# Filler matmuls into a reserved PSUM bank in the first, second and fourth aggregation loops, with the accumulation banks renumbered

A Trainium2 kernel in raw Bass, reviewed for correctness before it was run.

## The reference

~~~python
import numpy as np
import jax
import jax.numpy as jnp
def _softmax(x, axis=-1):
    return jax.nn.softmax(x, axis=axis)
def _gelu(x):
    return jax.nn.gelu(x, approximate=True)
def _silu(x):
    return jax.nn.silu(x)
def _sigmoid(x):
    return jax.nn.sigmoid(x)
def _layernorm(x, axis=-1, eps=1e-05):
    m = jnp.mean(x, axis=axis, keepdims=True)
    v = jnp.var(x, axis=axis, keepdims=True)
    return (x - m) / jnp.sqrt(v + eps)
def _scatter_add(tgt, idx, src, axis=0):
    return tgt.at[idx].add(src)
def _segment_sum(src, seg, n):
    return jax.ops.segment_sum(src, seg, n)
kernel_name = 'mk_gnn_resnorm_d4_gnn_r16_adb50e'
def setup_inputs(seed: int=0):
    np.random.seed(seed)
    _w = jnp.asarray
    def _rec_inputs():
        import jax
        import jax.numpy as jnp
        _gk = jax.random.key(seed)
        x = -0.0003713 + 1 * jax.random.normal(jax.random.fold_in(_gk, 1), (3125, 256), jnp.float32)
        src = jax.random.randint(jax.random.fold_in(_gk, 2), (100000,), 0, 3125, jnp.int32)
        dst = jax.random.randint(jax.random.fold_in(_gk, 3), (100000,), 0, 3125, jnp.int32)
        _o = jnp.argsort(dst, stable=True)
        src = src[_o]
        dst = dst[_o]
        edge_attr_3 = -1.09012e-05 + 0.99985 * jax.random.normal(jax.random.fold_in(_gk, 12), (100000, 3), jnp.float32)
        edge_attr_4 = 0.000126197 + 0.999763 * jax.random.normal(jax.random.fold_in(_gk, 13), (100000, 4), jnp.float32)
        edge_attr_8 = jax.random.uniform(jax.random.fold_in(_gk, 14), (100000, 8), jnp.float32, 0.0, 1)
        edge_weight = jax.random.uniform(jax.random.fold_in(_gk, 16), (100000,), jnp.float32, 0.0, 0.999998)
        return (x, src, dst, edge_attr_3, edge_attr_4, edge_attr_8, edge_weight)
    x, src, dst, edge_attr_3, edge_attr_4, edge_attr_8, edge_weight = _rec_inputs()
    def _L0_gnn_setup():
        import jax, jax.numpy as jnp
        import numpy as np
        N_NODES = 3125
        N_EDGES = 18750
        D = 256
        EPS = 1e-12
        def _gcn_layer(x, W, b, src, dst, norm, n_nodes):
            xt = x @ W
            msg = xt[src] * norm[:, None]
            agg = jax.ops.segment_sum(msg, dst, num_segments=n_nodes)
            return jax.nn.relu(agg + b)
        key = jax.random.key(seed)
        ks = jax.random.split(key, 10)
        h5_all = jax.random.normal(ks[0], (N_NODES, D), dtype=jnp.float32)
        edge_index = jax.random.randint(ks[1], (2, N_EDGES), 0, N_NODES, dtype=jnp.int64)
        edge_weight = jax.random.uniform(ks[2], (N_EDGES,), dtype=jnp.float32)
        s = 1.0 / np.sqrt(D)
        W6 = jax.random.normal(ks[3], (D, D), dtype=jnp.float32) * s
        b6 = jnp.zeros((D,), dtype=jnp.float32)
        W7 = jax.random.normal(ks[4], (D, D), dtype=jnp.float32) * s
        b7 = jnp.zeros((D,), dtype=jnp.float32)
        Wp = jax.random.normal(ks[5], (D, D), dtype=jnp.float32) * s
        bp = jnp.zeros((D,), dtype=jnp.float32)
        return {'h5_all': h5_all, 'edge_index': edge_index, 'edge_weight': edge_weight, 'W6': W6, 'b6': b6, 'W7': W7, 'b7': b7, 'Wp': Wp, 'bp': bp}
    _L0_gnn_all = _L0_gnn_setup()
    _L0_gnn_in = {k: v for k, v in _L0_gnn_all.items() if k in ('W6', 'b6', 'W7', 'b7', 'Wp', 'bp')}
    del _L0_gnn_all
    def _L1_gnn_setup():
        import jax, jax.numpy as jnp
        import numpy as np
        N_NODES = 1250
        N_EDGES = 20000
        MUL = 64
        NUM_BASIS = 8
        INV_SQRT3 = 0.5773502691896258
        EPS = 1e-05
        key = jax.random.key(seed)
        k = jax.random.split(key, 16)
        return {'node_hiddens': jax.random.normal(k[0], (N_NODES, 4 * MUL), dtype=jnp.float32), 'edge_attr': jax.random.uniform(k[1], (N_EDGES, NUM_BASIS), dtype=jnp.float32), 'edge_sh': jax.random.normal(k[2], (N_EDGES, 4), dtype=jnp.float32), 'w1_s': jax.random.normal(k[3], (MUL, MUL), dtype=jnp.float32), 'w1_v': jax.random.normal(k[4], (MUL, MUL), dtype=jnp.float32), 'wsc_s': jax.random.normal(k[5], (MUL, MUL), dtype=jnp.float32), 'wsc_v': jax.random.normal(k[6], (MUL, MUL), dtype=jnp.float32), 'w2_s': jax.random.normal(k[7], (2 * MUL, MUL), dtype=jnp.float32), 'w2_v': jax.random.normal(k[8], (2 * MUL, MUL), dtype=jnp.float32), 'fc_w1': jax.random.normal(k[9], (NUM_BASIS, 64), dtype=jnp.float32), 'fc_w2': jax.random.normal(k[10], (64, 64), dtype=jnp.float32), 'fc_w3': jax.random.normal(k[11], (64, 4 * MUL), dtype=jnp.float32), 'g_s': jnp.ones((MUL,), dtype=jnp.float32), 'g_v': jnp.ones((MUL,), dtype=jnp.float32), 'edge_index': jax.random.randint(k[12], (2, N_EDGES), 0, N_NODES)}
    _L1_gnn_all = _L1_gnn_setup()
    _L1_gnn_in = {k: v for k, v in _L1_gnn_all.items() if k in ('w1_s', 'w1_v', 'wsc_s', 'wsc_v', 'w2_s', 'w2_v', 'fc_w1', 'fc_w2', 'fc_w3', 'g_s', 'g_v')}
    del _L1_gnn_all
    def _L2_gnn_setup():
        import jax, jax.numpy as jnp
        import numpy as np
        N = 3125
        E = 25000
        IN = 256
        H = 8
        D = 32
        EF = 3
        key = jax.random.key(seed)
        ks = jax.random.split(key, 8)
        x = jax.random.normal(ks[0], (N, IN), dtype=jnp.float32)
        edge_index = jax.random.randint(ks[1], (2, E), 0, N, dtype=jnp.int64)
        edge_attr = jax.random.normal(ks[2], (E, EF), dtype=jnp.float32)
        W = jax.random.normal(ks[3], (H * D, IN), dtype=jnp.float32) * np.float32(np.sqrt(2.0 / (IN + H * D)))
        a_src = jax.random.normal(ks[4], (H, D), dtype=jnp.float32) * np.float32(np.sqrt(2.0 / (H + D)))
        a_dst = jax.random.normal(ks[5], (H, D), dtype=jnp.float32) * np.float32(np.sqrt(2.0 / (H + D)))
        edge_W = jax.random.normal(ks[6], (H * D, EF), dtype=jnp.float32) * np.float32(np.sqrt(2.0 / (EF + H * D)))
        edge_b = jnp.zeros((H * D,), dtype=jnp.float32)
        bias = jnp.zeros((H * D,), dtype=jnp.float32)
        return {'x': x, 'W': W, 'a_src': a_src, 'a_dst': a_dst, 'edge_W': edge_W, 'edge_b': edge_b, 'bias': bias, 'edge_attr': edge_attr, 'edge_index': edge_index}
    _L2_gnn_all = _L2_gnn_setup()
    _L2_gnn_in = {k: v for k, v in _L2_gnn_all.items() if k in ('W', 'a_src', 'a_dst', 'edge_W', 'edge_b', 'bias')}
    del _L2_gnn_all
    def _L3_gnn_setup():
        import jax, jax.numpy as jnp
        import numpy as np
        N_NODES = 625
        N_EDGES = 20000
        D_IN = 256
        D_OUT = 256
        key = jax.random.key(seed)
        k1, k2, k3, k4, k5 = jax.random.split(key, 5)
        row = jax.random.randint(k1, (N_EDGES,), 0, N_NODES, dtype=jnp.int32)
        col = jax.random.randint(k2, (N_EDGES,), 0, N_NODES, dtype=jnp.int32)
        X = jax.random.normal(k3, (N_NODES, D_IN), dtype=jnp.float32)
        W = jax.random.normal(k4, (D_IN, D_OUT), dtype=jnp.float32) * (1.0 / np.sqrt(D_IN))
        b = jax.random.normal(k5, (D_OUT,), dtype=jnp.float32) * 0.01
        return {'row': row, 'col': col, 'X': X, 'W': W, 'b': b}
    _L3_gnn_all = _L3_gnn_setup()
    _L3_gnn_in = {k: v for k, v in _L3_gnn_all.items() if k in ('W', 'b')}
    del _L3_gnn_all
    return {'x': x, 'src': src, 'dst': dst, 'edge_attr_3': edge_attr_3, 'edge_attr_4': edge_attr_4, 'edge_attr_8': edge_attr_8, 'edge_weight': edge_weight, 'L0_gnn_W6': _L0_gnn_in['W6'], 'L0_gnn_b6': _L0_gnn_in['b6'], 'L0_gnn_W7': _L0_gnn_in['W7'], 'L0_gnn_b7': _L0_gnn_in['b7'], 'L0_gnn_Wp': _L0_gnn_in['Wp'], 'L0_gnn_bp': _L0_gnn_in['bp'], 'L1_gnn_w1_s': _L1_gnn_in['w1_s'], 'L1_gnn_w1_v': _L1_gnn_in['w1_v'], 'L1_gnn_wsc_s': _L1_gnn_in['wsc_s'], 'L1_gnn_wsc_v': _L1_gnn_in['wsc_v'], 'L1_gnn_w2_s': _L1_gnn_in['w2_s'], 'L1_gnn_w2_v': _L1_gnn_in['w2_v'], 'L1_gnn_fc_w1': _L1_gnn_in['fc_w1'], 'L1_gnn_fc_w2': _L1_gnn_in['fc_w2'], 'L1_gnn_fc_w3': _L1_gnn_in['fc_w3'], 'L1_gnn_g_s': _L1_gnn_in['g_s'], 'L1_gnn_g_v': _L1_gnn_in['g_v'], 'L2_gnn_W': _L2_gnn_in['W'], 'L2_gnn_a_src': _L2_gnn_in['a_src'], 'L2_gnn_a_dst': _L2_gnn_in['a_dst'], 'L2_gnn_edge_W': _L2_gnn_in['edge_W'], 'L2_gnn_edge_b': _L2_gnn_in['edge_b'], 'L2_gnn_bias': _L2_gnn_in['bias'], 'L3_gnn_W': _L3_gnn_in['W'], 'L3_gnn_b': _L3_gnn_in['b']}
def reference(x, src, dst, edge_attr_3, edge_attr_4, edge_attr_8, edge_weight, L0_gnn_W6, L0_gnn_b6, L0_gnn_W7, L0_gnn_b7, L0_gnn_Wp, L0_gnn_bp, L1_gnn_w1_s, L1_gnn_w1_v, L1_gnn_wsc_s, L1_gnn_wsc_v, L1_gnn_w2_s, L1_gnn_w2_v, L1_gnn_fc_w1, L1_gnn_fc_w2, L1_gnn_fc_w3, L1_gnn_g_s, L1_gnn_g_v, L2_gnn_W, L2_gnn_a_src, L2_gnn_a_dst, L2_gnn_edge_W, L2_gnn_edge_b, L2_gnn_bias, L3_gnn_W, L3_gnn_b):
    import jax
    import jax.numpy as jnp
    def _L0_gnn_ref(h5_all, edge_index, edge_weight, W6, b6, W7, b7, Wp, bp):
        import jax, jax.numpy as jnp
        import numpy as np
        N_NODES = 3125
        N_EDGES = 18750
        D = 256
        EPS = 1e-12
        def _gcn_layer(x, W, b, src, dst, norm, n_nodes):
            xt = x @ W
            msg = xt[src] * norm[:, None]
            agg = jax.ops.segment_sum(msg, dst, num_segments=n_nodes)
            return jax.nn.relu(agg + b)
        src, dst = (edge_index[0], edge_index[1])
        deg_out = jax.ops.segment_sum(edge_weight, src, num_segments=N_NODES)
        deg_in = jax.ops.segment_sum(edge_weight, dst, num_segments=N_NODES)
        norm = edge_weight * jax.lax.rsqrt(deg_out[src] * deg_in[dst] + EPS)
        h6 = _gcn_layer(h5_all, W6, b6, src, dst, norm, N_NODES)
        h7 = _gcn_layer(h6, W7, b7, src, dst, norm, N_NODES)
        out = h7 @ Wp + bp
        return out
    def _L1_gnn_ref(node_hiddens, edge_attr, edge_sh, w1_s, w1_v, wsc_s, wsc_v, w2_s, w2_v, fc_w1, fc_w2, fc_w3, g_s, g_v, edge_index):
        import jax, jax.numpy as jnp
        import numpy as np
        N_NODES = 1250
        N_EDGES = 20000
        MUL = 64
        NUM_BASIS = 8
        INV_SQRT3 = 0.5773502691896258
        EPS = 1e-05
        N = node_hiddens.shape[0]
        xs = node_hiddens[:, :MUL]
        xv = node_hiddens[:, MUL:].reshape(N, MUL, 3)
        h = jax.nn.silu(edge_attr @ fc_w1 * (1.0 / np.sqrt(float(NUM_BASIS))))
        h = jax.nn.silu(h @ fc_w2 * (1.0 / np.sqrt(64.0)))
        w = h @ fc_w3 * (1.0 / np.sqrt(64.0))
        wA, wB, wC, wD = jnp.split(w, 4, axis=1)
        inv = 1.0 / np.sqrt(float(MUL))
        sc_s = xs @ wsc_s * inv
        sc_v = jnp.einsum('nud,uv->nvd', xv, wsc_v) * inv
        ys = xs @ w1_s * inv
        yv = jnp.einsum('nud,uv->nvd', xv, w1_v) * inv
        src = edge_index[0]
        dst = edge_index[1]
        es = ys[dst]
        ev = yv[dst]
        sh0 = edge_sh[:, :1]
        sh1 = edge_sh[:, 1:]
        m0a = wA * es * sh0
        m0b = wD * jnp.einsum('eud,ed->eu', ev, sh1) * INV_SQRT3
        m1a = wB[:, :, None] * es[:, :, None] * sh1[:, None, :]
        m1b = wC[:, :, None] * ev * sh0[:, :, None]
        mid_s = jnp.concatenate([m0a, m0b], axis=1)
        mid_v = jnp.concatenate([m1a, m1b], axis=1)
        ns = jax.ops.segment_sum(mid_s, src, num_segments=N)
        nv = jax.ops.segment_sum(mid_v, src, num_segments=N)
        deg = jax.ops.segment_sum(jnp.ones((src.shape[0],), node_hiddens.dtype), src, num_segments=N)
        dn = jax.lax.rsqrt(jnp.maximum(deg, 1.0))
        ns = ns * dn[:, None]
        nv = nv * dn[:, None, None]
        inv2 = 1.0 / np.sqrt(2.0 * MUL)
        os_ = ns @ w2_s * inv2 + sc_s
        ov = jnp.einsum('nud,uv->nvd', nv, w2_v) * inv2 + sc_v
        os_ = os_ * jax.lax.rsqrt(jnp.mean(os_ * os_, axis=1, keepdims=True) + EPS) * g_s
        rms_v = jax.lax.rsqrt(jnp.mean(ov * ov, axis=(1, 2))[:, None, None] + EPS)
        ov = ov * rms_v * g_v[None, :, None]
        return jnp.concatenate([os_, ov.reshape(N, 3 * MUL)], axis=1)
    def _L2_gnn_ref(x, W, a_src, a_dst, edge_W, edge_b, bias, edge_attr, edge_index):
        import jax, jax.numpy as jnp
        import numpy as np
        N = 3125
        E = 25000
        IN = 256
        H = 8
        D = 32
        EF = 3
        n = x.shape[0]
        h = (x @ W.T).reshape(n, H, D)
        src, dst = (edge_index[0], edge_index[1])
        h_src = h[src]
        h_dst = h[dst]
        alpha = jnp.einsum('ehd,hd->eh', h_src, a_src) + jnp.einsum('ehd,hd->eh', h_dst, a_dst)
        enc = jax.nn.relu(edge_attr @ edge_W.T + edge_b).reshape(-1, H, D)
        alpha = alpha + jnp.sum(enc * h_dst, axis=-1)
        alpha = jnp.where(alpha >= 0, alpha, 0.2 * alpha)
        amax = jax.ops.segment_max(alpha, dst, num_segments=n)
        ex = jnp.exp(alpha - amax[dst])
        denom = jax.ops.segment_sum(ex, dst, num_segments=n)
        attn = ex / jnp.maximum(denom[dst], 1e-10)
        out = jax.ops.segment_sum(h_src * attn[..., None], dst, num_segments=n)
        return out.reshape(n, H * D) + bias
    def _L3_gnn_ref(row, col, X, W, b):
        import jax, jax.numpy as jnp
        import numpy as np
        N_NODES = 625
        N_EDGES = 20000
        D_IN = 256
        D_OUT = 256
        N = X.shape[0]
        E = row.shape[0]
        deg = 1.0 + jax.ops.segment_sum(jnp.ones((E,), X.dtype), col, num_segments=N)
        dinv = jax.lax.rsqrt(deg)
        XW = X @ W + b
        scaled = XW * dinv[:, None]
        msg = jax.ops.segment_sum(scaled[col], row, num_segments=N)
        out = (msg + scaled) * dinv[:, None]
        return out
    edge_index = jnp.stack([src, dst])
    x = _layernorm(x + _L0_gnn_ref(x, edge_index, edge_weight, L0_gnn_W6, L0_gnn_b6, L0_gnn_W7, L0_gnn_b7, L0_gnn_Wp, L0_gnn_bp), axis=-1)
    x = _layernorm(x + _L1_gnn_ref(x, edge_attr_8, edge_attr_4, L1_gnn_w1_s, L1_gnn_w1_v, L1_gnn_wsc_s, L1_gnn_wsc_v, L1_gnn_w2_s, L1_gnn_w2_v, L1_gnn_fc_w1, L1_gnn_fc_w2, L1_gnn_fc_w3, L1_gnn_g_s, L1_gnn_g_v, edge_index), axis=-1)
    x = _layernorm(x + _L2_gnn_ref(x, L2_gnn_W, L2_gnn_a_src, L2_gnn_a_dst, L2_gnn_edge_W, L2_gnn_edge_b, L2_gnn_bias, edge_attr_3, edge_index), axis=-1)
    x = _layernorm(x + _L3_gnn_ref(src, dst, x, L3_gnn_W, L3_gnn_b), axis=-1)
    return x
_drawn_inputs = setup_inputs
def setup_inputs(seed=0):
    import zlib
    import numpy as np
    out = dict(_drawn_inputs(seed))
    spreads = {'L0_gnn_b6': (0.0, 0.1),
     'L0_gnn_b7': (0.0, 0.1),
     'L0_gnn_bp': (0.0, 0.1),
     'L1_gnn_g_s': (1.0, 0.2),
     'L1_gnn_g_v': (1.0, 0.2),
     'L2_gnn_edge_b': (0.0, 0.1),
     'L2_gnn_bias': (0.0, 0.1)}
    factors = {'edge_weight': 4.645, 'L0_gnn_W6': 2.812, 'L3_gnn_b': 6.321}
    for name, (base, spread) in spreads.items():
        noise = np.random.default_rng([zlib.crc32(name.encode()), seed]).standard_normal(out[name].shape)
        drawn = base * np.exp(spread * noise) if base else spread * noise
        out[name] = jnp.asarray(drawn.astype(out[name].dtype))
    for name, factor in factors.items():
        out[name] = (out[name] * factor).astype(out[name].dtype)
    return out
~~~

## The kernel before

This version passed the check below.

Parts that the change does not touch are left out, as marked.

~~~python
from contextlib import ExitStack
import numpy as np
import concourse.bass as bass
from concourse import mybir
F32, I32, BF16 = mybir.dt.float32, mybir.dt.int32, mybir.dt.bfloat16
ALU, ACT, AX = mybir.AluOpType, mybir.ActivationFunctionType, mybir.AxisListType
def up(n, m):
    return -(-n // m) * m
P = 128
N, E, D = 3125, 100000, 256
NB = -(-N // P)
NPAD = NB * P
LAST = N - (NB - 1) * P
BJ = 16
EJ = up(-(-E // P), BJ)
EF = E - (P - 1) * EJ
PADS = EJ - EF
H, HD = 8, 32
MUL = 64
NCD = up((E + (P - 1) * NB) // P, 8)
GS = 2
NUS = up((E + (GS * P - 1) * NB) // (GS * P), 16)
NCS = NUS * GS
RD, RS = 8, 16
D_IDX, D_DL, D_W, D_EA, D_ONE, D_DST = 0, 1, 2, 3, 6, 7
NO_DST = 4095.0
S_IDX, S_SL, S_SH, S_EA = 0, 1, 2, 6
TW = D + H
BIG = float(2.0 ** 100)
# ... lines 30 to 55 left out
def program(nc, t, out):
    with ExitStack() as ctx:
        v, a, pe, g, sp = nc.vector, nc.scalar, nc.tensor, nc.gpsimd, nc.sync
        known = {}
        def signal(name):
            if name not in known:
                known[name] = Signal(ctx.enter_context(nc.semaphore(name)))
# ... lines 63 to 67 left out
        def slots(name, n):
            return Slots([ctx.enter_context(nc.semaphore(f"{name}{k}")) for k in range(n)])
        def dram(name, shape, dt=F32):
            return nc.dram_tensor(name, shape, dt, kind="Internal").ap()
        def sb(name, width, dt=F32, parts=P):
            return ctx.enter_context(nc.sbuf_tensor(name, [parts, width], dt))[:, :]
        ps = [ctx.enter_context(nc.psum_tensor(f"bank{i}", [P, 512], F32))[:, :] for i in range(8)]
# ... lines 75 to 83 left out
        JD, JS = up(NCD, P) // P, up(NUS, P) // P
        blk_d_dram, blk_s_dram = dram("blk_d_dram", (P, JD), I32), dram("blk_s_dram", (P, JS), I32)
        dl_dram, ea_dram = dram("dl_dram", (NCD, P), BF16), dram("ea_dram", (9, NCD, P), BF16)
        ident, iota = sb("ident", P), sb("iota", P)
        lane = sb("lane", 1)
        rec_d = sb("rec_d_sb", NCD * RD)
# ... lines 90 to 165 left out
        LW, HW = BJ * P // 2, (BJ * NB + 1) // 2
        WW = (BJ * 3 * NB + 1) // 2
# ... lines 168 to 174 left out
        QUARTERS = 4
        EH = EJ // QUARTERS
# ... lines 177 to 198 left out
        HT = BJ // 2
# ... lines 200 to 217 left out
        DIN = 9600
        NBATCH = EJ // BJ
        def prepare_pool():
            g.iota(iota, [[1, P]], base=0, channel_multiplier=0,
                   allow_small_or_imprecise_dtypes=True).then_inc(made.s, 1)
            g.iota(lane, [[0, 1]], base=0, channel_multiplier=1,
                   allow_small_or_imprecise_dtypes=True).then_inc(made.s, 1)
            g.memset(pad_s, 0.0).then_inc(made.s, 1)
            g.memset(pad_d, 0.0).then_inc(made.s, 1)
# ... lines 227 to 229 left out
            g.memset(pad_d.rearrange("p (c r) -> p c r", r=RD)[:, :, D_DST], NO_DST).then_inc(made.s, 1)
            g.iota(number_s, [[1, JS]], base=0, channel_multiplier=JS,
                   allow_small_or_imprecise_dtypes=True).then_inc(number_made.s, 1)
            g.iota(number_d, [[1, JD]], base=0, channel_multiplier=JD,
                   allow_small_or_imprecise_dtypes=True).then_inc(number_made.s, 1)
            g.wait_ge(prefilled.s, 32)
            g.wait_ge(attrs_staged.s, 4 * QUARTERS)
# ... lines 237 to 327 left out
        def start_tensor(k):
            pe.wait_ge(totals.s, k + 1)
            pe.matmul(ps[0][:, 4 * NB:5 * NB], before, nodes, start=True, stop=True)
            pe.matmul(ps[0][:, 5 * NB:6 * NB], ones, nodes, start=True, stop=True).then_inc(offsets_in.s, 1)
            pe.wait_ge(start_ready.s, k + 1)
        def rank_tensor(k, b):
# ... lines 334 to 346 left out
            pe.matmul(bank[:, 0:nk * NB].rearrange("p (j k) -> p j k", j=nk), ident, rows(carry, nk, NB),
                      start=True, stop=False)
            for q in range(BJ):
                ins = pe.matmul(bank[:, (q + 1) * NB:nk * NB].rearrange("p (j k) -> p j k", j=BJ - q),
# ... lines 351 to 357 left out
        def pick_tensor(k, b):
# ... lines 359 to 362 left out
            for half in range(2):
                pe.wait_ge(lanes_hot.s, 2 * at_b + half + 1)
                for q in range(half * HT, (half + 1) * HT):
                    ins = pe.matmul(ps[4][:, q * NB:(q + 1) * NB], lane_hot[half][:, q - half * HT, :],
                                    snap[at_b % 2][:, q, :], start=True, stop=True)
                ins.then_inc(picks_done.s, 1)
        def prepare_tensor():
# ... lines 370 to 430 left out
        def rows_vector(k, b, chunks):
# ... lines 432 to 444 left out
            if padded < BJ:
                n = BJ - padded
                then_v(v.tensor_scalar(place[:, 0:n], iota[:, 0:n], float(P * chunks + b * BJ + padded - EF), pad_lane,
                                       ALU.add, ALU.mult))
                then_v(v.tensor_tensor(place_hi[:, padded:BJ], place_hi[:, padded:BJ], place[:, 0:n], ALU.add))
# ... lines 450 to 459 left out
        def prepare_vector():
# ... lines 461 to 469 left out
            v.wait_ge(made.s, 2)
            v.tensor_scalar(ident, iota, lane[:, 0:1], None, ALU.is_equal)
            v.tensor_scalar(before, iota, lane[:, 0:1], None, ALU.is_gt)
            v.tensor_scalar(pad_lane, lane, float(P - 1), None, ALU.is_equal)
            v.tensor_scalar(ident_b, iota, lane[:, 0:1], None, ALU.is_equal)
            v.tensor_copy(iota_p, iota)
            then_v(v.tensor_scalar(lower_p, iota, lane[:, 0:1], None, ALU.is_lt))
            for k, (key, landed) in enumerate(((src_i, src_in), (dst_i, dst_in))):
                v.wait_ge(landed.s, 48)
# ... lines 479 to 534 left out
        RW = 16
# ... lines 536 to 552 left out
        NG = NCS // 8
# ... lines 554 to 591 left out
        def mlp_tensor():
            pe.wait_ge(deg_kept.s, 1)
            pe.wait_ge(fc_scaled.s, 1)
            for n in range(8 * NG + 14):
# ... lines 596 to 604 left out
                if c >= 0 and c % 8 == 0 and c // 8 < NG:
# ... lines 606 to 609 left out
                    for j in range(4):
                        ins = pe.matmul(ps[1][:, j * P:(j + 1) * P], fc1[:, j, :], rec_t[:, i % 2, :],
                                        start=True, stop=True)
                    ins.then_inc(first_done.s, 1)
                c = n - 10
                if c >= 0 and c % 8 == 0 and c // 8 < NG:
                    i = c // 8
                    pe.wait_ge(first_act.s, i + 1)
                    if i >= 1:
                        pe.wait_ge(second_act.s, i)
                    pe.matmul(ps[4], fc2, h1[:, i % 2, :], start=True, stop=True).then_inc(second_done.s, 1)
                c = n - 14
                if 0 <= c < NCS:
# ... lines 623 to 628 left out
                    pe.matmul(ps[5 + c % 3][:, 0:D], h2[half, i % 2, (k // 2) * P:(k // 2) * P + P],
                              fc3[half, :], start=True, stop=True).then_inc(third_done.s, 1)
            pe.wait_ge(deg_kept.s, 1)
            pe.wait_ge(second_act.s, NG)
# ... lines 633 to 716 left out
            sp.dma_start(buf, src).then_inc(weights_in.s, 16)
            weights_in.over(16)
        turned = cut(ring, 0, 1024, 4, 256)
        def linear_tensor(view, weight, width=D):
            for n in range(NB + 2):
                if n < NB:
                    if n >= 4:
                        pe.wait_ge(col_kept.s, col_kept.n(n - 3))
                    for k in range(2):
                        ins = pe.transpose(ps[n % 4][:, k * P:(k + 1) * P], view[:, n, k * P:(k + 1) * P], ident)
                    ins.then_inc(col_turned.s, 1)
                b = n - 2
                if b >= 0:
                    pe.wait_ge(col_kept.s, col_kept.n(b + 1))
                    if b >= 4:
                        pe.wait_ge(col_ended.s, col_ended.n(b - 3))
                    for k in range(2):
                        ins = pe.matmul(ps[4 + b % 4][:, 0:width], turned[:, b % 4, k * P:(k + 1) * P], weight[:, k, :],
                                        start=(k == 0), stop=(k == 1))
                    ins.then_inc(col_product.s, 1)
        def linear_keep(b):
            a.wait_ge(col_turned.s, col_turned.n(b + 1))
            if b >= 4:
                a.wait_ge(col_product.s, col_product.n(b - 3))
            a.copy(turned[:, b % 4, :], ps[b % 4][:, 0:D]).then_inc(col_kept.s, 1)
        def linear_scalar():
            for b in range(NB):
                linear_keep(b)
        def linear_over():
            for s in (col_turned, col_kept, col_product, col_ended):
                s.over(NB)
        def relu_bias_vector(view, bias):
            for b in range(NB):
                v.wait_ge(col_product.s, col_product.n(b + 1))
                v.tensor_tensor(view[:, b, :], ps[4 + b % 4][:, 0:D], bias, ALU.add).then_inc(col_ended.s, 1)
                v.wait_ge(col_ended.s, col_ended.n(b + 1))
                ins = v.tensor_scalar(view[:, b, :], view[:, b, :], 0.0, None, ALU.max)
            return ins
        x_zeroed, x_in, rec_in = signal("x_zeroed"), signal("x_in"), signal("rec_in")
        hot_made, din_picked, normed = signal("hot_made"), signal("din_picked"), signal("normed")
        norm_squared, norm_rooted = signal("norm_squared"), signal("norm_rooted")
        weighed, summed, added = signal("weighed"), signal("summed"), signal("added")
        RG = 24
        gathered = slots("gathered", RG)
        w6, w7, wp = (cut(wts, k * 512, 512, 2, D) for k in range(3))
        b6, b7, bp = (wts[:, 1536 + k * D:1536 + (k + 1) * D] for k in range(3))
        staged = cut(big, 0, NB * TW, NB, TW)
        acc0 = cut(acc, 0, NB * D, NB, D)
        xg = cut(big, NB * TW, RG * TW, RG, TW)
        onehot = cut(ring, 0, 1024, 8, P)
        dst_hot = [cut(ring, 1024 * (1 + k), 1024, 8, P) for k in range(3)]
        picked = cut(ring, 4096, 8 * P, 8, P)
        din_e, root = small[:, 0:8], small[:, 16:32]
        NT = up(NCD, P) // P
        row_parts = [acc[:, NB * D + k * 3 * NT * P // 2:NB * D + (k + 1) * 3 * NT * P // 2].bitcast(BF16)
                     .rearrange("p (s e) -> p s e", s=3) for k in range(2)]
        row_left = ring[:, 5120:5120 + NT * P]
        rows_turned, rows_split = signal("rows_turned"), signal("rows_split")
        rows_out = [signal(f"rows_out{k}") for k in range(2)]
        row_fields = (D_EA, D_EA + 1, D_EA + 2, D_DL)
        def last_chunk(g_i):
            return min(g_i * P, NCD - P)
        def rows_tensor():
            pe.wait_ge(rec_in.s, 16)
            for f, where in enumerate(row_fields):
                for g_i in range(NT):
                    c0 = last_chunk(g_i)
                    ins = pe.transpose(ps[2 * f + g_i // 4][:, g_i % 4 * P:(g_i % 4 + 1) * P],
                                       recd3[:, c0:c0 + P, where], ident)
                ins.then_inc(rows_turned.s, 1)
        def rows_vector_parts():
            for f in range(4):
                v.wait_ge(rows_turned.s, f + 1)
                if f >= 2:
                    v.wait_ge(rows_out[f % 2].s, 16 * 6)
                part = row_parts[f % 2]
                halves = ((0, 4 * P, ps[2 * f]), (4 * P, NT * P, ps[2 * f + 1]))
                for lo, hi, bank in halves:
                    ins = v.tensor_copy(part[:, 0, lo:hi], bank[:, 0:hi - lo])
                then_v(ins)
                if f < 3:
                    for lo, hi, bank in halves:
                        ins = v.tensor_tensor(row_left[:, lo:hi], bank[:, 0:hi - lo], part[:, 0, lo:hi], ALU.subtract)
                    then_v(ins)
                    then_v(v.tensor_copy(part[:, 1, :], row_left))
                    then_v(v.tensor_tensor(row_left, row_left, part[:, 1, :], ALU.subtract))
                    then_v(v.tensor_copy(part[:, 2, :], row_left))
# ... lines 804 to 829 left out
        def first_pool():
            g.wait_ge(table_out.s, table_out.n(0))
            g.wait_ge(rec_in.s, 16)
            for c in range(NCD):
                if c >= RG:
                    g.wait_ge(summed.s, summed.n(c - RG + 1))
                g.indirect_dma_start(
                    out=xg[:, c % RG, :], out_offset=None, in_=x_table,
                    in_offset=bass.IndirectOffsetOnAxis(ap=recd3i[:, c, D_IDX:D_IDX + 1], axis=0)
                ).then_inc(gathered.s(c, RG), 16)
        def first_vector():
            v.memset(x, 0.0).then_inc(x_zeroed.s, 1)
# ... lines 842 to 847 left out
            rows_vector_parts()
            v.wait_ge(din_in.s, 16)
            blk1, blk2 = Numbers(v, regs_v, blk_d_row, NB - 1), Numbers(v, regs_v2, blk_d_row, NB - 1)
            for n in range(NCD + 16):
                c = n - 2
                if 0 <= c < NCD and c % 8 == 0:
                    i = c // 8
                    if i >= 3:
                        v.wait_ge(weighed.s, weighed.n(8 * i - 16))
                    v.tensor_tensor(dst_hot[i % 3], rows(iota, 8, P), lanes(recd3[:, 8 * i:8 * i + 8, D_DL], 8, P),
                                    ALU.is_equal).then_inc(hot_made.s, 1)
                c = n - 3
                if 0 <= c < NCD:
                    i = c // 8
                    if c % 8 == 0:
                        v.wait_ge(hot_made.s, hot_made.n(i + 1))
                        if i >= 1:
                            v.wait_ge(din_picked.s, din_picked.n(i))
                    ins = v.tensor_tensor(picked[:, c % 8, :], dst_hot[i % 3][:, c % 8, :],
                                          acc[:, bass.ds(blk2.at(c) * P + DIN, P)], ALU.mult)
                    if c % 8 == 7:
                        then_v(ins)
                        v.tensor_reduce(din_e, picked, AX.X, ALU.add).then_inc(din_picked.s, 1)
                        v.wait_ge(din_picked.s, din_picked.n(i + 1))
                        for k in range(8 * i, 8 * i + 8):
                            v.wait_ge(gathered.s(k, RG), gathered.n(k, RG))
                        r0, at8 = (8 * i) % RG, root[:, 8 * (i % 2):8 * (i % 2) + 8]
                        then_v(v.tensor_tensor(at8, xg[:, r0:r0 + 8, D], din_e, ALU.mult))
                        v.tensor_scalar(at8, at8, EPS0, None, ALU.add).then_inc(norm_squared.s, 1)
                c = n - 4
                if 0 <= c < NCD and c % 8 == 7:
                    i = c // 8
                    at8 = root[:, 8 * (i % 2):8 * (i % 2) + 8]
                    v.wait_ge(norm_rooted.s, norm_rooted.n(i + 1))
                    then_v(v.reciprocal(at8, at8))
                    v.tensor_tensor(norm[:, 8 * i:8 * i + 8], at8, recd3[:, 8 * i:8 * i + 8, D_W],
                                    ALU.mult).then_inc(normed.s, 1)
                c = n - 16
                if c >= 0:
                    v.wait_ge(summed.s, summed.n(c + 1))
                    if c >= 1:
                        v.wait_ge(added.s, added.n(c))
                    here = acc[:, bass.ds(blk1.at(c) * D, D)]
                    v.tensor_tensor(here, here, ps[c % 8][:, 0:D], ALU.add).then_inc(added.s, 1)
        def first_scalar():
            for n in range(NCD + 12):
                c = n - 3
                if 0 <= c < NCD and c % 8 == 7:
                    i = c // 8
                    at8 = root[:, 8 * (i % 2):8 * (i % 2) + 8]
                    a.wait_ge(norm_squared.s, norm_squared.n(i + 1))
                    a.activation(at8, at8, ACT.Sqrt).then_inc(norm_rooted.s, 1)
                c = n - 12
                if c >= 0:
                    a.wait_ge(normed.s, normed.n(c // 8 + 1))
                    if c >= 8:
                        a.wait_ge(summed.s, summed.n(c - 7))
                    a.mul(onehot[:, c % 8, :], dst_hot[c // 8 % 3][:, c % 8, :],
                          norm[:, c:c + 1]).then_inc(weighed.s, 1)
        def first_tensor():
            rows_tensor()
            pe.wait_ge(rows_split.s, 4)
            for c in range(NCD):
                pe.wait_ge(gathered.s(c, RG), gathered.n(c, RG))
                pe.wait_ge(weighed.s, weighed.n(c + 1))
                if c >= 8:
                    pe.wait_ge(added.s, added.n(c - 7))
                pe.matmul(ps[c % 8][:, 0:D], onehot[:, c % 8, :], xg[:, c % RG, 0:D],
                          start=True, stop=True).then_inc(summed.s, 1)
        first_sync()
        first_pool()
        first_vector()
        first_scalar()
        first_tensor()
        gathered.over(NCD, RG)
        weighed.over(NCD)
        summed.over(NCD)
        added.over(NCD)
        meet()
        h6 = cut(big, 0, NB * D, NB, D)
        def h6_vector():
            v.wait_ge(weights_in.s, weights_in.n(0))
            relu_bias_vector(h6, b6).then_inc(table_ready.s, 1)
        pe.wait_ge(weights_in.s, weights_in.n(0))
        linear_tensor(acc0, w6)
        linear_scalar()
        h6_vector()
        linear_over()
        write_table(h6_table, h6)
        meet()
        R2 = 12
        hg = cut(ring, 0, R2 * D, R2, D)
        hot4 = cut(ring, R2 * D, 512, 4, P)
        def gather_pool(slot, table, index, count, ring_len):
            g.wait_ge(table_out.s, table_out.n(0))
            for c in range(count):
                if c >= ring_len:
                    g.wait_ge(summed.s, summed.n(c - ring_len + 1))
                g.indirect_dma_start(
                    out=slot[:, c % ring_len, :], out_offset=None, in_=table,
                    in_offset=bass.IndirectOffsetOnAxis(ap=index(c), axis=0)).then_inc(gathered.s(c, ring_len), 16)
        def second_vector():
            then_v(v.memset(acc0, 0.0))
            blk = Numbers(v, regs_v, blk_d_row, NB - 1)
            for n in range(NCD + 2):
                if n < NCD:
                    if n >= 4:
                        v.wait_ge(summed.s, summed.n(n - 3))
                    v.tensor_scalar(hot4[:, n % 4, :], iota, recd3[:, n, D_DL:D_DL + 1], norm[:, n:n + 1],
                                    ALU.is_equal, ALU.mult).then_inc(weighed.s, 1)
                c = n - 2
                if c >= 0:
                    v.wait_ge(summed.s, summed.n(c + 1))
                    if c >= 1:
                        v.wait_ge(added.s, added.n(c))
                    here = acc[:, bass.ds(blk.at(c) * D, D)]
                    v.tensor_tensor(here, here, ps[c % 8][:, 0:D], ALU.add).then_inc(added.s, 1)
        def second_tensor():
            for c in range(NCD):
                pe.wait_ge(gathered.s(c, R2), gathered.n(c, R2))
                pe.wait_ge(weighed.s, weighed.n(c + 1))
                if c >= 8:
                    pe.wait_ge(added.s, added.n(c - 7))
                pe.matmul(ps[c % 8][:, 0:D], hot4[:, c % 4, :], hg[:, c % R2, :],
                          start=True, stop=True).then_inc(summed.s, 1)
        gather_pool(hg, h6_table, lambda c: recd3i[:, c, D_IDX:D_IDX + 1], NCD, R2)
        second_vector()
        second_tensor()
        gathered.over(NCD, R2)
        weighed.over(NCD)
        summed.over(NCD)
        added.over(NCD)
        meet()
        h7 = h6
        linear_tensor(acc0, w7)
        linear_scalar()
        then_v(relu_bias_vector(h7, b7))
        linear_over()
        meet()
        def residual_vector():
            for b in range(NB):
                v.wait_ge(col_product.s, col_product.n(b + 1))
                v.tensor_tensor(x3[:, b, :], x3[:, b, :], ps[4 + b % 4][:, 0:D], ALU.add).then_inc(col_ended.s, 1)
                v.wait_ge(col_ended.s, col_ended.n(b + 1))
                ins = v.tensor_tensor(x3[:, b, :], x3[:, b, :], bp, ALU.add)
            then_v(ins)
        linear_tensor(h7, wp)
        linear_scalar()
        residual_vector()
        linear_over()
        layernorm_vector()
        root_scalar(rstd)
        meet()
        recs3 = cut(big, 0, NCS * RS, NCS, RS)
        w1 = wts[0:MUL, 0:2 * MUL]
        wsc = wts[0:MUL, 128:128 + 2 * MUL]
        w2 = wts[:, 256:256 + 2 * MUL]
        gain_s, gain_v = wts[:, 1280:1280 + MUL], wts[:, 1344:1344 + MUL]
        acc1 = cut(acc, 0, NB * 512, NB, 512)
        turned1 = cut(ring, 0, 1024, 2, 512)
        neg_sl = norm[:, 0:NCS]
        keys_kept = signal("keys_kept")
        def vector_parts(bank, b):
            for q in range(4):
                part = x3[:, b, 0:MUL] if q == 0 else x3[:, b, MUL + q - 1:4 * MUL:3]
                ins = pe.transpose(bank[0:MUL, q * P:(q + 1) * P], part, ident)
            return ins
        def parts_product(bank, at0, cols, weights):
            for q in range(4):
                w = weights[:, 0:MUL] if q == 0 else weights[:, MUL:2 * MUL]
                ins = pe.matmul(bank[:, at0 + q * MUL:at0 + (q + 1) * MUL], cols[0:MUL, q * P:(q + 1) * P], w,
                                start=True, stop=True)
            return ins
        def y_sync():
# ... lines 1022 to 1069 left out
        RY = 7
# ... lines 1071 to 1109 left out
        def third_scalar():
            a.wait_ge(keys_kept.s, 1)
            for n in range(NCS + 7):
# ... lines 1113 to 1123 left out
                if 0 <= c < NCS:
                    i, hot = c // 4, oh1[c // 4 % 2]
                    if c % 4 == 0 and i >= 2:
                        a.wait_ge(summed.s, summed.n(4 * i - 4))
                    ins = a.activation(hot[:, c % 4, :], iota, ACT.Abs, bias=neg_sl[:, c:c + 1])
                    if c % 4 == 3:
                        then_a(ins)
                        a.activation(hot, hot, ACT.Relu, bias=1.0, scale=-1.0).then_inc(hot_made.s, 1)
        def third_vector():
            then_v(v.memset(acc, 0.0))
            blk = Numbers(v, regs_v, blk_s_row, NB - 1)
            for n in range(NCS + 3):
# ... lines 1136 to 1156 left out
                if c >= 0 and c % GS == GS - 1:
                    u = c // GS
                    v.wait_ge(summed.s, summed.n(c + 1))
                    if u >= 1:
                        v.wait_ge(added.s, added.n(u))
                    here = acc[:, bass.ds(blk.at(u) * 512, 512)]
                    v.tensor_tensor(here, here, ps[6 + u % 2], ALU.add).then_inc(added.s, 1)
        def third_tensor():
            for c in range(NCS):
# ... lines 1166 to 1172 left out
                if c % GS == 0 and u >= 2:
                    pe.wait_ge(added.s, added.n(u - 1))
                pe.matmul(ps[6 + u % 2], oh1[c // 4 % 2][:, c % 4, :], mid[:, c % 2, 0:512],
                          start=(c % GS == 0), stop=(c % GS == GS - 1)).then_inc(summed.s, 1)
# ... lines 1177 to 1184 left out
        summed.over(NCS)
        added.over(NUS)
        hot_made.over(NCS // 4)
        meet()
# ... lines 1189 to 1193 left out
        def output_tensor():
            for n in range(NB + 1):
# ... lines 1196 to 1203 left out
                if b >= 0:
# ... lines 1205 to 1207 left out
                    for q in range(4):
                        pe.matmul(ps[2 + b % 2][:, q * MUL:(q + 1) * MUL], turned_a[:, b % 2, q * P:(q + 1) * P],
                                  w2[:, 0:MUL] if q == 0 else w2[:, MUL:2 * MUL], start=True, stop=True)
                    parts_product(ps[2 + b % 2], D, turned_x[:, b % 2, :], wsc).then_inc(col_product.s, 1)
        def output_scalar():
# ... lines 1213 to 1262 left out
        NBT = up(NCD, 16) // 16
# ... lines 1264 to 1289 left out
        CH = NCD // 2
# ... lines 1291 to 1313 left out
        def attention_tensor():
            pe.wait_ge(ends_flags.s, ends_flags.n(1))
            for k, flag in enumerate((flag0, flag1)):
                for half in range(2):
                    ins = pe.matmul(ps[2 * k + half][:, 0:CH], flag, dst[:, half * CH:(half + 1) * CH],
                                    start=True, stop=True)
            ins.then_inc(ends_spread.s, 1)
            pe.wait_ge(weights_in.s, weights_in.n(0))
# ... lines 1322 to 1387 left out
        def attention_constants_vector():
# ... lines 1389 to 1406 left out
            for turn in (turn_in, turn_f, turn_b):
                v.tensor_scalar(turn, turn, -BIG, None, ALU.mult)
            v.tensor_scalar(step, iota, -1.0, lane[:, 0:1], ALU.add, ALU.is_equal)
            then_v(v.tensor_scalar(h_of, iota, lane[:, 0:1], None, ALU.is_equal))
            v.tensor_tensor(step, step, h_of, ALU.subtract)
            then_v(v.tensor_reduce(hmask, ident.rearrange("p (c h) -> p h c", h=H), AX.X, ALU.add))
# ... lines 1413 to 1436 left out
        RB = 16
# ... lines 1438 to 1485 left out
        def logits_tensor():
            blk = Numbers(pe, regs_t, blk_d_row, NB - 1)
            pe.wait_ge(consts_made.s, consts_made.n(1))
            for n in range(NCD + 24):
                c = n
                if c < NCD:
# ... lines 1492 to 1504 left out
                    pe.matmul(ps[3 + c % 2][:, 0:D], ea_t[i % 2][0:96, k * P:(k + 1) * P], wexp[0:96, :],
                              start=True, stop=True).then_inc(enc_done.s, 1)
                c = n - 4
                if c >= 0 and c % 16 == 0 and c // 16 < NBT:
# ... lines 1509 to 1513 left out
                    pe.matmul(ps[6][0:parts, 0:P], node_of[:, 0:parts], step,
                              start=True, stop=True).then_inc(turns_made.s, 1)
                for i in range(NBT):
                    end = min(16 * i + 15, NCD - 1)
# ... lines 1518 to 1524 left out
                    if n == end + 12:
# ... lines 1526 to 1530 left out
                        pe.matmul(ps[7][0:H, P:P + 32], hmask[0:parts, :], picks[0:parts].rearrange("p s c -> p (s c)"),
                                  start=True, stop=True).then_inc(max_turned.s, 1)
        def logits_scalar():
            a.wait_ge(consts_made.s, consts_made.n(1))
# ... lines 1535 to 1568 left out
        def logits_vector():
# ... lines 1570 to 1576 left out
            for n in range(NCD + 16):
# ... lines 1578 to 1598 left out
                for i in range(NBT):
                    end = min(16 * i + 15, NCD - 1)
                    parts = in_batch(i) * H
                    if n == end + 2:
                        here = alpha[:, 16 * i:end + 1, :]
                        r0 = 16 * (i % 2)
                        v.wait_ge(reduced_heads.s, reduced_heads.n(end + 1))
                        v.wait_ge(added_logits.s, added_logits.n(end + 1))
                        then_v(v.tensor_tensor(here, here, reds[:, r0:r0 + parts // H, :], ALU.add))
                        v.scalar_tensor_tensor(out=here, in0=here, scalar=0.2, in1=here, op0=ALU.mult,
                                               op1=ALU.max).then_inc(logits_kept.s, 1)
                    if n == end + 8:
# ... lines 1611 to 1662 left out
        def sums_scalar():
            for n in range(NCD + 6):
                if n < NCD and n % 4 == 0:
# ... lines 1666 to 1668 left out
                    for k in range(4):
                        ins = a.activation(hot[:, k, :], iota, ACT.Abs, bias=recd3[:, n + k, D_DL:D_DL + 1], scale=-1.0)
                    then_a(ins)
                    a.activation(hot, hot, ACT.Relu, bias=1.0, scale=-1.0).then_inc(hot_made.s, 1)
# ... lines 1673 to 1680 left out
        def sums_tensor():
            pe.wait_ge(carried.s, carried.n(1))
            k = 0
            for half in range(2):
                cs = slice(half * CH, (half + 1) * CH)
                for h in range(H):
                    for reach in (fwd, bwd):
                        if k >= 8:
                            pe.wait_ge(carry_used.s, carry_used.n(k - 7))
                        pe.matmul(ps[k % 8][:, 0:CH], lanes(ident[0:H, h:h + 1], 1, P)[:, 0, :], reach[:, cs],
                                  start=True, stop=True).then_inc(carry_spread.s, 1)
                        k += 1
            pe.wait_ge(carry_used.s, carry_used.n(4 * H))
            pe.wait_ge(accs_zeroed.s, accs_zeroed.n(1))
            for c in range(NCD):
                pe.wait_ge(hot_made.s, hot_made.n(c // 4 + 1))
                pe.wait_ge(msgs_v.s, msgs_v.n(c + 1))
                if c >= 8:
                    pe.wait_ge(added.s, added.n(c - 7))
                pe.matmul(ps[c % 8][:, 0:TW], oh3[c // 4 % OH3][:, c % 4, :], msg[:, c % 8, :],
                          start=True, stop=True).then_inc(summed.s, 1)
        def carry_vector():
            v.tensor_tensor_scan(reach_f, turn_f, fwd, -BIG, ALU.add, ALU.max)
# ... lines 1704 to 1722 left out
        def sums_vector():
            blk = Numbers(v, regs_v, blk_d_row, NB - 1)
            v.wait_ge(accs_zeroed.s, accs_zeroed.n(1))
            for n in range(NCD + 4):
# ... lines 1727 to 1730 left out
                if c >= 0:
                    v.wait_ge(summed.s, summed.n(c + 1))
                    if c >= 1:
                        v.wait_ge(added.s, added.n(c))
                    here = big[:, bass.ds(blk.at(c) * TW, TW)]
                    v.tensor_tensor(here, here, ps[c % 8][:, 0:TW], ALU.add).then_inc(added.s, 1)
            v.wait_ge(added.s, added.n(NCD))
        sums_sync()
        sums_pool()
# ... lines 1740 to 1743 left out
        summed.over(NCD)
        added.over(NCD)
        meet()
        den = ring[:, 0:NB * H].rearrange("p (b h) -> p b h", h=H)
# ... lines 1748 to 1751 left out
                o2 = hsrc[:, b, 0:D]
                v.tensor_tensor(o2.rearrange("p (h d) -> p h d", h=H), o2.rearrange("p (h d) -> p h d", h=H),
                                lanes(den[:, b, :], H, HD), ALU.mult)
                then_v(v.tensor_tensor(x3[:, b, :], x3[:, b, :], bias, ALU.add))
                ins = v.tensor_tensor(x3[:, b, :], x3[:, b, :], o2, ALU.add)
            then_v(ins)
            layernorm_vector()
        attention_end_vector()
        root_scalar(rstd)
        meet()
        w3, b3 = cut(wts, 0, 512, 2, D), wts[:, 512:512 + D]
        dinv = small[:, 0:NB]
        scaled = cut(big, 0, NB * D, NB, D)
        R4 = 12
        sg = cut(ring, 0, R4 * D, R4, D)
        oh4 = cut(ring, R4 * D, 4 * P, 4, P)
        stored = signal("stored")
        def scaled_vector():
            v.tensor_scalar(dinv, deg_d[:, NB:2 * NB], 1.0, None, ALU.add).then_inc(var_ready.s, 1)
            reciprocal_of_root(dinv)
            v.wait_ge(weights_in.s, weights_in.n(0))
            for b in range(NB):
                v.wait_ge(col_product.s, col_product.n(b + 1))
                v.tensor_tensor(scaled[:, b, :], ps[4 + b % 4][:, 0:D], b3, ALU.add).then_inc(col_ended.s, 1)
                v.wait_ge(col_ended.s, col_ended.n(b + 1))
                ins = v.tensor_scalar(scaled[:, b, :], scaled[:, b, :], dinv[:, b:b + 1], None, ALU.mult)
            ins.then_inc(table_ready.s, 1)
            then_v(v.memset(acc0, 0.0))
        def fourth_vector():
            blk = Numbers(v, regs_v, blk_s_row, NB - 1)
            for n in range(NCS + 3):
                if n < NCS:
                    if n >= 4:
                        v.wait_ge(summed.s, summed.n(n - 3))
                    v.tensor_scalar(oh4[:, n % 4, :], iota, sl_s[:, n:n + 1], None, ALU.is_equal
                                    ).then_inc(hot_made.s, 1)
                c = n - 3
                if c >= 0 and c % GS == GS - 1:
                    u = c // GS
                    v.wait_ge(summed.s, summed.n(c + 1))
                    if u >= 1:
                        v.wait_ge(added.s, added.n(u))
                    here = acc[:, bass.ds(blk.at(u) * D, D)]
                    v.tensor_tensor(here, here, ps[4 + u % 4][:, 0:D], ALU.add).then_inc(added.s, 1)
        def fourth_tensor():
            for c in range(NCS):
                u = c // GS
                pe.wait_ge(hot_made.s, hot_made.n(c + 1))
                pe.wait_ge(gathered.s(c, R4), gathered.n(c, R4))
                if c % GS == 0 and u >= 4:
                    pe.wait_ge(added.s, added.n(u - 3))
                pe.matmul(ps[4 + u % 4][:, 0:D], oh4[:, c % 4, :], sg[:, c % R4, :],
                          start=(c % GS == 0), stop=(c % GS == GS - 1)).then_inc(summed.s, 1)
        def end_vector():
            v.wait_ge(added.s, added.n(NUS))
            for b in range(NB):
                then_v(v.tensor_tensor(acc0[:, b, :], acc0[:, b, :], scaled[:, b, :], ALU.add))
                ins = v.scalar_tensor_tensor(out=x3[:, b, :], in0=acc0[:, b, :], scalar=dinv[:, b:b + 1],
                                             in1=x3[:, b, :], op0=ALU.mult, op1=ALU.add)
            then_v(ins)
            layernorm_vector()
            v.drain().then_inc(table_ready.s, 1)
        def end_sync():
            sp.wait_ge(table_ready.s, table_ready.n(1))
            sp.dma_start(out[0:(NB - 1) * P, :].rearrange("(b p) k -> p b k", p=P),
                         x3[:, 0:NB - 1, :]).then_inc(stored.s, 16)
            sp.dma_start(out[(NB - 1) * P:N, :], x3[0:LAST, NB - 1, :]).then_inc(stored.s, 16)
            sp.wait_ge(stored.s, 32)
        hot_made.over(NCD // 4)
        load(w3, two("L3_gnn_W"))
        load(b3, everywhere("L3_gnn_b", D))
        pe.wait_ge(weights_in.s, weights_in.n(0))
        linear_tensor(x3, w3)
        root_scalar(dinv)
        linear_scalar()
        scaled_vector()
        linear_over()
        write_table(scaled_table, scaled)
        v.wait_ge(table_out.s, table_out.n(0))
        meet()
        gather_pool(sg, scaled_table, lambda c: idx_s[:, c:c + 1], NCS, R4)
        fourth_vector()
        fourth_tensor()
        end_vector()
        root_scalar(rstd)
        end_sync()
        for eng in (v, a, pe, g):
            eng.wait_ge(stored.s, 32)
class Marks(dict):
    pass
_INS = ['x', 'src', 'dst', 'edge_attr_3', 'edge_attr_4', 'edge_attr_8', 'edge_weight', 'L0_gnn_W6', 'L0_gnn_b6',
        'L0_gnn_W7', 'L0_gnn_b7', 'L0_gnn_Wp', 'L0_gnn_bp', 'L1_gnn_w1_s', 'L1_gnn_w1_v', 'L1_gnn_wsc_s',
        'L1_gnn_wsc_v', 'L1_gnn_w2_s', 'L1_gnn_w2_v', 'L1_gnn_fc_w1', 'L1_gnn_fc_w2', 'L1_gnn_fc_w3', 'L1_gnn_g_s',
        'L1_gnn_g_v', 'L2_gnn_W', 'L2_gnn_a_src', 'L2_gnn_a_dst', 'L2_gnn_edge_W', 'L2_gnn_edge_b', 'L2_gnn_bias',
        'L3_gnn_W', 'L3_gnn_b']
def kernel(**inputs):
    import concourse.bacc as bacc
# ... lines 1849 to 1851 left out
    for name in _INS:
        arr = np.ascontiguousarray(inputs[name])
        arrays[f"in_{name}"] = arr
        tensors[name] = nc.dram_tensor(f"in_{name}", arr.shape, mybir.dt.from_np(arr.dtype), kind="ExternalInput").ap()
    result = nc.dram_tensor("result", (N, D), F32, kind="ExternalOutput").ap()
# ... lines 1857 to 1860 left out
~~~

## The change

The aggregation loops of layers 0 and 3 leave TensorE idle between small one-hot products, so its clock gate can fall back to half rate. The change issues one extra 512-column bf16 matmul per chunk, from operands already in SBUF, into a bank that nothing reads. Bank 7 is freed for it: the first two loops now rotate over seven banks, and the fourth uses banks 3 to 6. The real products and sums are meant to stay the same.

~~~diff
--- before.py
+++ after.py
@@ -756,8 +756,9 @@
         hot_made, din_picked, normed = signal("hot_made"), signal("din_picked"), signal("normed")
         norm_squared, norm_rooted = signal("norm_squared"), signal("norm_rooted")
         weighed, summed, added = signal("weighed"), signal("summed"), signal("added")
         RG = 24
+        big_spare = x[:, 0:D].bitcast(BF16)
         gathered = slots("gathered", RG)
         w6, w7, wp = (cut(wts, k * 512, 512, 2, D) for k in range(3))
         b6, b7, bp = (wts[:, 1536 + k * D:1536 + (k + 1) * D] for k in range(3))
         staged = cut(big, 0, NB * TW, NB, TW)
@@ -887,9 +888,9 @@
                     v.wait_ge(summed.s, summed.n(c + 1))
                     if c >= 1:
                         v.wait_ge(added.s, added.n(c))
                     here = acc[:, bass.ds(blk1.at(c) * D, D)]
-                    v.tensor_tensor(here, here, ps[c % 8][:, 0:D], ALU.add).then_inc(added.s, 1)
+                    v.tensor_tensor(here, here, ps[c % 7][:, 0:D], ALU.add).then_inc(added.s, 1)
         def first_scalar():
             for n in range(NCD + 12):
                 c = n - 3
                 if 0 <= c < NCD and c % 8 == 7:
@@ -903,18 +904,21 @@
                     if c >= 8:
                         a.wait_ge(summed.s, summed.n(c - 7))
                     a.mul(onehot[:, c % 8, :], dst_hot[c // 8 % 3][:, c % 8, :],
                           norm[:, c:c + 1]).then_inc(weighed.s, 1)
+        def spare_product():
+            pe.matmul(ps[7], iota[:, 0:P // 2].bitcast(BF16), big_spare, start=True, stop=True)
         def first_tensor():
             rows_tensor()
             pe.wait_ge(rows_split.s, 4)
             for c in range(NCD):
                 pe.wait_ge(gathered.s(c, RG), gathered.n(c, RG))
                 pe.wait_ge(weighed.s, weighed.n(c + 1))
-                if c >= 8:
-                    pe.wait_ge(added.s, added.n(c - 7))
-                pe.matmul(ps[c % 8][:, 0:D], onehot[:, c % 8, :], xg[:, c % RG, 0:D],
+                if c >= 7:
+                    pe.wait_ge(added.s, added.n(c - 6))
+                pe.matmul(ps[c % 7][:, 0:D], onehot[:, c % 8, :], xg[:, c % RG, 0:D],
                           start=True, stop=True).then_inc(summed.s, 1)
+                spare_product()
         first_sync()
         first_pool()
         first_vector()
         first_scalar()
@@ -960,17 +964,18 @@
                     v.wait_ge(summed.s, summed.n(c + 1))
                     if c >= 1:
                         v.wait_ge(added.s, added.n(c))
                     here = acc[:, bass.ds(blk.at(c) * D, D)]
-                    v.tensor_tensor(here, here, ps[c % 8][:, 0:D], ALU.add).then_inc(added.s, 1)
+                    v.tensor_tensor(here, here, ps[c % 7][:, 0:D], ALU.add).then_inc(added.s, 1)
         def second_tensor():
             for c in range(NCD):
                 pe.wait_ge(gathered.s(c, R2), gathered.n(c, R2))
                 pe.wait_ge(weighed.s, weighed.n(c + 1))
-                if c >= 8:
-                    pe.wait_ge(added.s, added.n(c - 7))
-                pe.matmul(ps[c % 8][:, 0:D], hot4[:, c % 4, :], hg[:, c % R2, :],
+                if c >= 7:
+                    pe.wait_ge(added.s, added.n(c - 6))
+                pe.matmul(ps[c % 7][:, 0:D], hot4[:, c % 4, :], hg[:, c % R2, :],
                           start=True, stop=True).then_inc(summed.s, 1)
+                spare_product()
         gather_pool(hg, h6_table, lambda c: recd3i[:, c, D_IDX:D_IDX + 1], NCD, R2)
         second_vector()
         second_tensor()
         gathered.over(NCD, R2)
@@ -1791,18 +1796,19 @@
                     v.wait_ge(summed.s, summed.n(c + 1))
                     if u >= 1:
                         v.wait_ge(added.s, added.n(u))
                     here = acc[:, bass.ds(blk.at(u) * D, D)]
-                    v.tensor_tensor(here, here, ps[4 + u % 4][:, 0:D], ALU.add).then_inc(added.s, 1)
+                    v.tensor_tensor(here, here, ps[3 + u % 4][:, 0:D], ALU.add).then_inc(added.s, 1)
         def fourth_tensor():
             for c in range(NCS):
                 u = c // GS
                 pe.wait_ge(hot_made.s, hot_made.n(c + 1))
                 pe.wait_ge(gathered.s(c, R4), gathered.n(c, R4))
                 if c % GS == 0 and u >= 4:
                     pe.wait_ge(added.s, added.n(u - 3))
-                pe.matmul(ps[4 + u % 4][:, 0:D], oh4[:, c % 4, :], sg[:, c % R4, :],
+                pe.matmul(ps[3 + u % 4][:, 0:D], oh4[:, c % 4, :], sg[:, c % R4, :],
                           start=(c % GS == 0), stop=(c % GS == GS - 1)).then_inc(summed.s, 1)
+                spare_product()
         def end_vector():
             v.wait_ge(added.s, added.n(NUS))
             for b in range(NB):
                 then_v(v.tensor_tensor(acc0[:, b, :], acc0[:, b, :], scaled[:, b, :], ALU.add))
~~~

## The check

The check is the build for the chip, then a run in the instruction-level simulator with its race detector on. The run must end, and the outputs must be finite and agree with the reference within bounds. The ways it can end:

A. it passes
B. a data race: two accesses to the same memory (SBUF, PSUM or DRAM) that nothing orders, a PSUM bank conflict among them
C. a semaphore race: a wait that different increments can meet, or an increment or clear that is not ordered with a wait and can change what the wait sees
D. deadlock or hang: instructions wait on each other for ever, whether the build finds the cycle, the simulator stops, or the run times out
E. NaN or inf turns up in an output or on the way
F. wrong values: finite, but they differ from the reference by more than the check allows
G. a read of memory that was never written or still holds another tile's data, or an access out of bounds
H. the build refuses the kernel: no space, an operand or instruction that the hardware rules do not allow, or a check of the builder such as low-precision accumulation
I. the chip stops the program with an error

## The review, before the run

**Most doubtful: the filler's read of `x` at the end of the fourth loop.** `big_spare = x[:, 0:D].bitcast(BF16)` covers the bytes of `x3[:, 0, :]`. `spare_product()` carries no `then_inc`, so only a later PE increment can prove that it has finished.

- In loops one and two such an increment exists. `meet()` follows, and `residual_vector` writes `x3` only after `v.wait_ge(col_product.s, ...)`, which later PE matmuls raise.
- In the fourth loop, each filler but the last is followed by a real matmul that raises `summed`.
- At c = NCS-1 the real matmul raises `summed` first and the filler is issued after it. PE then only does `wait_ge(stored.s, 32)`.
- VectorE waits for `summed.n(NCS)`, adds, and enters `end_vector` on `added.n(NUS)`. It then writes `x3[:, b, :]` at b = 0 with `scalar_tensor_tensor`, and `layernorm_vector` presumably writes it again.
- There is no `meet()` between `fourth_tensor()` and `end_vector()`. The last filler's read and this write are therefore unordered, a write-after-read hazard on SBUF. In time the filler (about 0.2 µs warm) probably ends first, but no semaphore says so.

**Second doubt: what the filler multiplies.** Half of the bf16 values in `big_spare` are the low 16 bits of fp32 numbers.

- Their exponent field is all ones about once in 256. Over 128 × 256 values that gives roughly 128 NaN or inf operands.
- About 40% of the low-half columns of `ps[7]` become NaN, and even the zero weights give 0·NaN.
- No instruction reads this result, and each later user of bank 7 begins with `start=True` and reads only what it wrote. The outputs stay finite.
- A simulator that rejects non-finite intermediates would stop at the first filler. The stated check speaks only of outputs.

**Seven-bank rotation.** Product c reuses the bank of c-7, and `added.n(c - 6)` means adds 0 to c-7 are done. The vector side reads `ps[c % 7]` after `summed.n(c + 1)`. Producer and consumer agree in both loops.

**Deadlock.** In `first_vector`, add c-7 comes at n = c+9. By then the loop has needed gathers up to c+6, which need `summed` only up to chunk c-18. It has also needed roots up to group end c+5, and the ScalarE products before those need `summed` only up to about c-13. PE has already finished c-1. In `second_vector` the adds lag by two. No cycle.

**Fourth-loop banks.** `ps[3 + u % 4]` is used on both sides, and `added.n(u - 3)` still guards four slots. Bank 3 was last read by ScalarE in `linear_keep`, and bank 7 by `scaled_vector`. Both come before `meet()`.

**Bank 7 in the first loop.** `rows_tensor` puts field 3 in banks 6 and 7. `pe.wait_ge(rows_split.s, 4)` and the first `weighed` wait come before the first filler. Successive fillers overwrite on the same in-order engine. Where later phases read bank 7, a PE increment comes after the fillers.

**First-loop read of `x`.** It is zeroed by `v.memset(x, 0.0)` and then loaded by DMA. PE follows `gathered`, hence `table_out`. The omitted lines should wait on `x_in` before staging the table, but this is not visible.

**Operands.** `iota[:, 0:P // 2].bitcast(BF16)` is 128×128 and `big_spare` is 128×512. The output is 512 fp32, exactly one bank, which fits the one-bank limit in the Trainium skill's PSUM page. Both operands are bf16, and `iota` is not rewritten in the code shown.

**Semaphore totals.** The fillers increment nothing, so every `over(...)` count stays right.

The place that deserves least trust is the last filler of `fourth_tensor` against the block-0 write in `end_vector`.

Chances: A 12%, B 48%, C 1%, D 2%, E 31%, F 1%, G 2%, H 2%, I 1%.

Forecast: B

## The result

The version produced NaN or inf.

~~~text
NonfiniteError: x_res has 148 nan elements, 0.225830078125%
~~~

## The repair

A later version passed the same check. Against the failing version:

~~~diff
--- before.py
+++ after.py
@@ -751,19 +751,19 @@
                 v.tensor_tensor(view[:, b, :], ps[4 + b % 4][:, 0:D], bias, ALU.add).then_inc(col_ended.s, 1)
                 v.wait_ge(col_ended.s, col_ended.n(b + 1))
                 ins = v.tensor_scalar(view[:, b, :], view[:, b, :], 0.0, None, ALU.max)
             return ins
         x_zeroed, x_in, rec_in = signal("x_zeroed"), signal("x_in"), signal("rec_in")
         hot_made, din_picked, normed = signal("hot_made"), signal("din_picked"), signal("normed")
         norm_squared, norm_rooted = signal("norm_squared"), signal("norm_rooted")
         weighed, summed, added = signal("weighed"), signal("summed"), signal("added")
         RG = 24
-        big_spare = x[:, 0:D].bitcast(BF16)
+        spare = rows(iota.bitcast(BF16), 2, 2 * P)
         gathered = slots("gathered", RG)
         w6, w7, wp = (cut(wts, k * 512, 512, 2, D) for k in range(3))
         b6, b7, bp = (wts[:, 1536 + k * D:1536 + (k + 1) * D] for k in range(3))
         staged = cut(big, 0, NB * TW, NB, TW)
         acc0 = cut(acc, 0, NB * D, NB, D)
         xg = cut(big, NB * TW, RG * TW, RG, TW)
         onehot = cut(ring, 0, 1024, 8, P)
         dst_hot = [cut(ring, 1024 * (1 + k), 1024, 8, P) for k in range(3)]
         picked = cut(ring, 4096, 8 * P, 8, P)
@@ -900,19 +900,20 @@
                     a.activation(at8, at8, ACT.Sqrt).then_inc(norm_rooted.s, 1)
                 c = n - 12
                 if c >= 0:
                     a.wait_ge(normed.s, normed.n(c // 8 + 1))
                     if c >= 8:
                         a.wait_ge(summed.s, summed.n(c - 7))
                     a.mul(onehot[:, c % 8, :], dst_hot[c // 8 % 3][:, c % 8, :],
                           norm[:, c:c + 1]).then_inc(weighed.s, 1)
         def spare_product():
-            pe.matmul(ps[7], iota[:, 0:P // 2].bitcast(BF16), big_spare, start=True, stop=True)
+            pe.matmul(ps[7].rearrange("p (o k) -> p o k", o=2), iota[:, 0:P // 2].bitcast(BF16), spare,
+                      start=True, stop=True)
         def first_tensor():
             rows_tensor()
             pe.wait_ge(rows_split.s, 4)
             for c in range(NCD):
                 pe.wait_ge(gathered.s(c, RG), gathered.n(c, RG))
                 pe.wait_ge(weighed.s, weighed.n(c + 1))
                 if c >= 7:
                     pe.wait_ge(added.s, added.n(c - 6))
                 pe.matmul(ps[c % 7][:, 0:D], onehot[:, c % 8, :], xg[:, c % RG, 0:D],
~~~

## Why

**The fault.** The new filler reads fp32 bits as bf16 numbers. Its moving operand is `big_spare = x[:, 0:D].bitcast(BF16)`, used in `pe.matmul(ps[7], iota[:, 0:P // 2].bitcast(BF16), big_spare, start=True, stop=True)`. Each fp32 word of `x` becomes two bf16 elements.

- The upper half is the fp32 value truncated, so it is finite whenever the fp32 value is finite.
- The lower half is the last 16 mantissa bits. Its eight "exponent" bits are arbitrary, and when all are ones the element is NaN, or inf in the rare case that the seven bits below are zero.

**The arithmetic of the message.** The tool reports 148 NaN elements as 0.225830078125%. That makes the tensor 148 / 0.00225830078125 = 65536 elements, which is 128 × 512.

Both the bf16 view of `x[:, 0:D]` and the result in `ps[7]` have that size. The name and the count tell them apart:

- A NaN in the operand makes its whole output column NaN, on all 128 rows.
- The code names the PSUM tensors `bank0` to `bank7` (`nc.psum_tensor(f"bank{i}", ...)`), and the message names `x_res`.
- With uniform low bits about 100 of the 256 low-half columns hold a NaN, so the result would have some 12,800 NaN or more. 148 is far too few for the result; the message fits the moving operand.

If the low bits are uniform, 32768 low halves × 254/65536 gives about 127 NaN, with a spread of about 11. The observed 148 is compatible. An unwritten region is unlikely: `v.memset(x, 0.0)` covers all of `x`, though part of its ordering before PE lies in lines left out. Zeros would give no NaN, so `x` already held real data.

**Where it stops.** The first filler in code order follows the first real product of `first_tensor`. A check on matmul operands would stop there, before the later loops. The message does not print the trip or the loop, but the mechanism is the same in each.

**The repair.** The curing line is `spare = rows(iota.bitcast(BF16), 2, 2 * P)`, together with `spare` in place of `big_spare` in the matmul.

- `iota` holds the integers 0 to 127. Each fits in the upper 16 bits of its fp32 word, so upper halves are exact bf16 integers and lower halves are zero.
- Both operands are now finite. A sum is at most 63 × 127 × 128, about one million, well inside fp32.

From its other uses, `rows` repeats a row, so the 256 bf16 columns are read twice and 512 columns still stream. The line `ps[7].rearrange("p (o k) -> p o k", o=2)` only gives the output the same 2 × 256 shape and has no part in removing the NaN. The renumbered banks and changed waits are untouched by the repair, and the repaired version passed with them.

This is a cure: the non-finite values no longer exist, and no check was relaxed.

**What stays open.** The last filler of `fourth_tensor` read block 0 of `x` with no increment behind it, while `end_vector` writes `x3[:, b, :]` at b = 0. If the run ended in the first loop, the race detector never reached this pair. The repair also removes the pair, because nothing shown rewrites `iota` after its setup. So neither run settles whether a race would have been reported.

## On a chip

By the code, the NaN would probably do no harm to the outputs on a chip: nothing shown reads the filler's result in `ps[7]`, and the later users of that bank that are shown begin with `start=True`. The PSUM page of the Trainium skill says that such a matmul overwrites the data, so the NaN is not accumulated. No chip run is shown, and nothing shown says that the chip reports non-finite operands.

## The review in hindsight

The review named the cause under "what the filler multiplies". It saw that the low 16 bits of fp32 words can be NaN, estimated about 128 NaN or inf operands, and said a checker of intermediates "would stop at the first filler". It then chose B, with E at 31%.

The step that went wrong is "The stated check speaks only of outputs." That was taken as enough to rank the NaN below the race, although outcome E reads "NaN or inf turns up in an output or on the way". The NaN was close to certain from the arithmetic; only the checker's reach was open, and that wording answered it.

Order in the program pointed the same way. The first filler runs in the first aggregation loop, while the suspected hazard needs the last filler of the fourth. Asked which comes first, the NaN precedes the race by nearly all of the four layers.

The unordered read is a real gap in the code shown, but no run confirms that it would be reported. The bank, wait and deadlock counts agree with the repaired version, which kept them and passed.

## What to carry to other kernels

A bitcast of fp32 data to bf16 makes a number of every low half, and about one in 256 such patterns is NaN or inf when the low bits are arbitrary. A dummy matmul whose result is discarded still needs finite operands, because this checker rejected a non-finite value that no output depended on. Feed such work from a constant whose bits are known to be finite numbers in both halves, such as small integers held in fp32, and check that nothing rewrites it while the work may still read it. When a checker prints a count and a percentage, divide them: the tensor size, with the printed name and the count to be expected, can show which operand is meant.
